# A change to a kernel

A Trainium2 kernel in Tile for eight cores. Each change is traced through the code before it is run; then its result is given, and at the end why.

## The inputs

From the reference program:

~~~python
kernel_name = 'mk_adj_resnorm_d2_adj_r2_b7542e'
~~~

The reference program's inputs, by name, type and shape, before any split over the cores:

~~~text
x: bfloat16 [8192, 128]
adj: bfloat16 [8192, 8192]
L0_gnn_weight: bfloat16 [128, 128]
L1_gnn_W_msg: bfloat16 [128, 128]
L1_gnn_b_msg: bfloat16 [128]
L1_gnn_W_ih: bfloat16 [384, 128]
L1_gnn_W_hh: bfloat16 [384, 128]
L1_gnn_b_ih: bfloat16 [384]
L1_gnn_b_hh: bfloat16 [384]
~~~

## The kernel

This version passes the check below.

~~~python
import concourse.bass as bass
import concourse.tile as tile
from concourse import mybir
from concourse.masks import make_identity
BF = mybir.dt.bfloat16
F32 = mybir.dt.float32
U32 = mybir.dt.uint32
ALU = mybir.AluOpType
ACTF = mybir.ActivationFunctionType
ENG = mybir.EngineType
N = 8192
NB = 8
P = 128
CA = 6
ORDER = [0, 4, 1, 5, 2, 6, 3, 7]
def input_shard_spec():
    return {
        "x": (("core_a", "core_b", "hbm"), None),
        "adj": (("core_a", "core_b", "hbm"), None),
    }
def kernel(tc, ins, outs):
    nc = tc.nc
    x, adj = ins["x"], ins["adj"]
    out = outs[0]
    groups = [list(range(8))]
    with (
        tc.tile_pool(name="big", bufs=1) as big,
        tc.tile_pool(name="cst", bufs=1) as cst,
        tc.tile_pool(name="sm", bufs=4) as sm,
    ):
        AT = big.tile([P, 32, 1024, 2], BF, name="AT")
        ATu = AT[:].rearrange("p a i e -> p a (i e)").bitcast(U32)
        DSP = [big.tile([P, 8, 2, P], BF, name=f"DSP{k}") for k in range(4)]
        X1 = [big.tile([P, 8, P], BF, name=f"X1_{b}") for b in range(NB)]
        def DS(b):
            k, e = divmod(b, 2)
            return DSP[k][:, :, e, :]
        with tc.collective(
            replica_groups=groups,
            shared_outs=[t[:] for t in DSP + X1],
            sems=21,
        ) as cc:
            stage_cm = tc.tile_pool(name="stage", bufs=5)
            stage = stage_cm.__enter__()
            stages = {}
            av = adj[:, :].rearrange(
                "(s k r e) (c z l) -> s k e z r c l", s=4, k=4, e=2, c=8, z=4
            )
            def load(b, s):
                k, e = divmod(b, 2)
                st = stage.tile([P, 2048], BF, name="st")
                for g in range(4):
                    nc.sync.dma_start(
                        out=st[32 * g : 32 * g + 32, :].rearrange("p (c l) -> p c l", c=8),
                        in_=av[s, k, e, g],
                    )
                stages[(b, s)] = st
            for s in range(4):
                load(0, s)
            xo = cst.tile([P, NB, P], BF, name="xo")
            for g in range(4):
                nc.scalar.dma_start(
                    out=xo[32 * g : 32 * g + 32, :, :].rearrange("p (k e) f -> p k (e f)", e=2),
                    in_=x[g * 256 : (g + 1) * 256, :].rearrange("(k q e) f -> q k (e f)", k=4, e=2),
                )
            w0 = cst.tile([P, P], BF, name="w0")
            nc.gpsimd.dma_start(out=w0[:], in_=ins["L0_gnn_weight"][:, :])
            ident = cst.tile([P, P], BF, name="ident")
            make_identity(nc, ident[:])
            ones = cst.tile([P, 1], BF, name="ones")
            nc.gpsimd.memset(ones[:], 1.0)
            mhalf = cst.tile([P, 1], F32, name="mhalf")
            nc.gpsimd.memset(mhalf[:], -0.5)
            epsl = cst.tile([P, 1], F32, name="epsl")
            nc.gpsimd.memset(epsl[:], 1e-5)
            epsd = cst.tile([P, 1], F32, name="epsd")
            nc.gpsimd.memset(epsd[:], 1e-6)
            zer = cst.tile([P, 512], BF, name="zer")
            nc.gpsimd.memset(zer[:], 0.0)
            sel = cst.tile([P, 4, P], F32, name="sel")
            nc.gpsimd.memset(sel[:], 0.0)
            wr = cst.tile([P, 7, P], BF, name="wr")
            nc.gpsimd.dma_start(out=wr[:, 0, :], in_=ins["L1_gnn_W_msg"][:, :])
            nc.gpsimd.dma_start(
                out=wr[:, 1:4, :], in_=ins["L1_gnn_W_ih"][:, :].rearrange("(t g) f -> g t f", t=3)
            )
            nc.gpsimd.dma_start(
                out=wr[:, 4:7, :], in_=ins["L1_gnn_W_hh"][:, :].rearrange("(t g) f -> g t f", t=3)
            )
            br = cst.tile([P, 7], BF, name="br")
            with nc.allow_non_contiguous_dma(reason="small bias vectors"):
                nc.gpsimd.dma_start(
                    out=br[:, 0:1], in_=ins["L1_gnn_b_msg"][:].rearrange("(g o) -> g o", o=1)
                )
                nc.gpsimd.dma_start(
                    out=br[:, 1:4], in_=ins["L1_gnn_b_ih"][:].rearrange("(t g) -> g t", t=3)
                )
                nc.gpsimd.dma_start(
                    out=br[:, 4:7], in_=ins["L1_gnn_b_hh"][:].rearrange("(t g) -> g t", t=3)
                )
            jj = cst.tile([P, 32], F32, name="jj")
            nc.vector.tensor_reduce(
                out=jj[:], in_=ident[:].rearrange("p (g r) -> p r g", g=4),
                axis=mybir.AxisListType.X, op=ALU.add,
            )
            for s in range(4):
                nc.vector.tensor_copy(out=sel[:, s, 32 * s : 32 * s + 32], in_=jj[:])
            wT = cst.tile([P, 7, P], BF, name="wT")
            S = cst.tile([P, NB, P], BF, name="S")
            dso = cst.tile([P, NB, P], BF, name="dso")
            dv = cst.tile([P, NB], F32, name="dv")
            x1o = cst.tile([P, NB, P], BF, name="x1o")
            pair = cst.tile([P, 2, NB, P], BF, name="pair")
            x1T, oo = pair[:, 0], pair[:, 1]
            junk = pair[:].rearrange("p t b f -> p (t b f)")[:, 0 : CA * 256]
            bias = cst.tile([P, 7], F32, name="bias")
            brz = cst.tile([P, 3], F32, name="brz")
            dummy = cst.tile([P, 1], F32, name="dummy")
            ov = out[:, :].rearrange("(c z k q e) f -> z k q c (e f)", c=8, z=4, k=4, e=2)
            with (
                tc.tile_pool(name="pp", bufs=1, space=bass.MemoryType.PSUM) as pp,
                tc.manual_schedule(engines={ENG.PE, ENG.DVE, ENG.Activation, ENG.Pool}),
            ):
                bk = [pp.tile([P, 512], F32, name=f"bk{i}") for i in range(8)]
                bb = [t[:].bitcast(BF).rearrange("p (b f) -> p b f", f=P) for t in bk]
                def acc(rb):
                    return bk[rb // 4][:, (rb % 4) * P : (rb % 4 + 1) * P]
                nc.scalar.activation(out=dummy[:], in_=epsl[:], func=ACTF.Sqrt)
                for h in range(2):
                    nc.tensor.matmul(
                        bk[h][:], lhsT=zer[:, 0:P], rhs=zer[:],
                        start=True, stop=False, skip_group_check=True,
                    )
                def support_in():
                    xT = stage.tile([P, NB, P], BF, name="xT", bufs=1)
                    for q in range(NB):
                        nc.tensor.transpose(bb[4][:, q, :], xo[:, q, :], ident[:])
                    nc.vector.tensor_copy(out=xT[:], in_=bb[4])
                    for q in range(NB):
                        nc.tensor.matmul(
                            bk[5 + q // 4][:, (q % 4) * P : (q % 4 + 1) * P],
                            lhsT=xT[:, q, :], rhs=w0[:],
                            start=(q % 4 == 0), stop=(q % 4 == 3), skip_group_check=True,
                        )
                def support_out():
                    for h, op in enumerate([nc.scalar.copy, nc.vector.tensor_copy]):
                        op(out=S[:, 4 * h : 4 * h + 4, :].rearrange("p b f -> p (b f)"), in_=bk[5 + h][:])
                def weights_in():
                    for w in range(7):
                        nc.tensor.transpose(bb[4][:, w, :], wr[:, w, :], ident[:])
                def weights_out():
                    nc.vector.tensor_copy(out=wT[:], in_=bb[4][:, 0:7, :])
                    nc.gpsimd.tensor_copy(out=bias[:], in_=br[:])
                    nc.gpsimd.tensor_tensor(
                        out=brz[:, 0:2], in0=bias[:, 1:3], in1=bias[:, 4:6], op=ALU.add
                    )
                    nc.gpsimd.tensor_scalar(
                        out=brz[:, 2:3], in0=brz[:, 1:2], scalar1=-1.0, scalar2=None, op0=ALU.mult
                    )
                def ATs(ck, e, b):
                    return AT[:, ck, b * P : (b + 1) * P, e]
                def mm(rb, jb):
                    k, e = divmod(jb, 2)
                    for R in range(8):
                        nc.tensor.matmul(
                            acc(rb), lhsT=ATs(R * 4 + k, e, rb), rhs=DS(jb)[:, R, :],
                            start=False, stop=(jb == NB - 1 and R == 7), skip_group_check=True,
                        )
                def loop(b):
                    nc.tensor.matmul(
                        acc(b), lhsT=ident[:], rhs=dso[:, b, :],
                        start=False, stop=False, skip_group_check=True,
                    )
                def scale(b):
                    last = b == NB - 1
                    dg = bk[2 + b % 2][:, b // 2 : b // 2 + 1]
                    dd = sm.tile([P, 1], F32, name="dd")
                    nc.scalar.activation(out=dd[:], in_=dg, func=ACTF.Identity, bias=epsd[:])
                    nc.gpsimd.tensor_tensor(out=dv[:, b : b + 1], in0=dd[:], in1=mhalf[:], op=ALU.pow)
                    eng = nc.vector if last else nc.gpsimd
                    eng.tensor_scalar(
                        out=dso[:, b, :], in0=S[:, b, :], scalar1=dv[:, b : b + 1], scalar2=None,
                        op0=ALU.mult,
                    )
                    cc.remote_dma_broadcast_einops(
                        DS(b), dso[:, b, :], remote_sem=cc.sems[b], repeat="R p f -> S p R f"
                    )
                    cc.wait_inc(cc.sems[b], 16, acquire=[DS(b)])
                for b in range(NB):
                    part = sm.tile([P, 4], F32, name="part")
                    for s in range(4):
                        if b:
                            load(b, s)
                        i0 = b * P + 32 * s
                        st = stages[(b, s)]
                        nc.vector.transpose(
                            out=ATu[:, :, i0 : i0 + 32],
                            in_=st[:].bitcast(U32).rearrange("p (a q) -> p a q", a=32),
                        )
                        nc.scalar.activation(
                            out=junk, in_=st[:, 0 : CA * 256], func=ACTF.Copy,
                            accum_out=part[:, s : s + 1],
                        )
                        if b == 0 and s == 1:
                            support_in()
                        if b == 0 and s == 2:
                            support_out()
                        if b == 1 and s == 1:
                            weights_out()
                        if b and s == 0:
                            scale(b - 1)
                    dg = bk[2 + b % 2][:, b // 2 : b // 2 + 1]
                    for s in range(4):
                        nc.tensor.matmul(
                            dg, lhsT=sel[:, s, :], rhs=part[:, s : s + 1],
                            start=(s == 0), stop=False, skip_group_check=True,
                        )
                    for t in range(8 * CA, 64):
                        nc.tensor.matmul(
                            dg, lhsT=ATs(t // 2, t % 2, b), rhs=ones[:],
                            start=False, stop=(t == 63), skip_group_check=True,
                        )
                    if b == 0:
                        weights_in()
                    else:
                        for jb in range(b - 1):
                            mm(b, jb)
                        for rb in range(b + 1):
                            mm(rb, b - 1)
                        loop(b - 1)
                scale(NB - 1)
                loop(NB - 1)
                def finish0(rb, mv, y, sd):
                    rs = sm.tile([P, 1], F32, name="rs")
                    nc.vector.reciprocal(out=rs[:], in_=sd[:])
                    nc.vector.tensor_scalar(
                        out=x1o[:, rb, :], in0=y[:], scalar1=mv[:, 0:1], scalar2=rs[:],
                        op0=ALU.subtract, op1=ALU.mult,
                    )
                    cc.remote_dma_broadcast_einops(
                        X1[rb][:], x1o[:, rb, :], remote_sem=cc.sems[8 + rb], repeat="R p f -> S p R f"
                    )
                    cc.wait_inc(cc.sems[8 + rb], 16, acquire=[X1[rb][:]])
                held = None
                for rb in ORDER:
                    mm(rb, NB - 1)
                    y = sm.tile([P, P], F32, name="y")
                    nc.vector.scalar_tensor_tensor(
                        out=y[:], in0=acc(rb), scalar=dv[:, rb : rb + 1],
                        in1=xo[:, rb, :], op0=ALU.mult, op1=ALU.add,
                    )
                    if held:
                        finish0(*held)
                    st6 = sm.tile([P, 6], F32, name="st6")
                    nc.vector.bn_stats(out=st6[:], in_=y[:])
                    mv = sm.tile([P, 2], F32, name="mv")
                    nc.vector.bn_aggr(out=mv[:], in_=st6[:])
                    sd = sm.tile([P, 1], F32, name="sd")
                    nc.scalar.activation(out=sd[:], in_=mv[:, 1:2], func=ACTF.Sqrt, bias=epsl[:])
                    held = (rb, mv, y, sd)
                finish0(*held)
                nc.scalar.activation(out=dummy[:], in_=epsl[:], func=ACTF.Sigmoid)
                stage_cm.__exit__(None, None, None)
                wk_cm = tc.tile_pool(name="wk", bufs=2)
                wk = wk_cm.__enter__()
                def flip(h):
                    for j in range(4):
                        nc.tensor.transpose(bb[6][:, 4 * h + j, :], x1o[:, 4 * h + j, :], ident[:])
                    nc.scalar.copy(out=x1T[:, 4 * h : 4 * h + 4, :], in_=bb[6][:, 4 * h : 4 * h + 4, :])
                pg = [bk[0], bk[1]]
                ph, pn, pm = bk[2], bk[3], bk[7]
                def hidden(b0, nb):
                    w = nb * P
                    xTc = x1T[:, b0 : b0 + nb, :].rearrange("p b f -> p (b f)")
                    for gi in range(2):
                        nc.tensor.matmul(
                            pg[gi][:, 0:w], lhsT=wT[:, 4 + gi, :], rhs=xTc,
                            start=True, stop=False, skip_group_check=True,
                        )
                    nc.tensor.matmul(ph[:, 0:w], lhsT=wT[:, 6, :], rhs=xTc, start=True, stop=True)
                def gru(b0, nb, ag, o, final):
                    w = nb * P
                    c = slice(o * P, o * P + w)
                    b0 = b0 + o
                    pys = [pm, bk[6]][o % 2]
                    xTc = x1T[:, b0 : b0 + nb, :].rearrange("p b f -> p (b f)")
                    agT = wk.tile([P, 512], BF, name="agT")
                    nc.vector.tensor_copy(out=agT[:, 0:w], in_=ag[:, c])
                    yield
                    nc.tensor.matmul(pys[:, 0:w], lhsT=wT[:, 0, :], rhs=agT[:, 0:w], start=True, stop=True)
                    ms = wk.tile([P, 512], BF, name="ms")
                    nc.scalar.activation(out=ms[:, 0:w], in_=pys[:, 0:w], func=ACTF.Relu, bias=bias[:, 0:1])
                    yield
                    for gi in range(2):
                        nc.tensor.matmul(
                            pg[gi][:, c], lhsT=wT[:, 1 + gi, :], rhs=ms[:, 0:w],
                            start=False, stop=True, skip_group_check=True,
                        )
                    nc.tensor.matmul(
                        pn[:, c], lhsT=wT[:, 3, :], rhs=ms[:, 0:w], start=True, stop=True,
                        skip_group_check=True,
                    )
                    gr = wk.tile([P, 512], BF, name="gr")
                    nc.scalar.activation(out=gr[:, 0:w], in_=pg[0][:, c], func=ACTF.Sigmoid, bias=brz[:, 0:1])
                    t1 = wk.tile([P, 512], F32, name="t1")
                    nc.vector.scalar_tensor_tensor(
                        out=t1[:, 0:w], in0=ph[:, c], scalar=bias[:, 6:7], in1=gr[:, 0:w],
                        op0=ALU.add, op1=ALU.mult,
                    )
                    nc.vector.tensor_tensor(out=t1[:, 0:w], in0=t1[:, 0:w], in1=pn[:, c], op=ALU.add)
                    yield
                    gz = wk.tile([P, 512], BF, name="gz")
                    nc.scalar.activation(out=gz[:, 0:w], in_=pg[1][:, c], func=ACTF.Sigmoid, bias=brz[:, 1:2])
                    nn = wk.tile([P, 512], BF, name="nn")
                    nc.scalar.activation(out=nn[:, 0:w], in_=t1[:, 0:w], func=ACTF.Tanh, bias=bias[:, 3:4])
                    xz = wk.tile([P, 512], BF, name="xz")
                    nc.vector.scalar_tensor_tensor(
                        out=xz[:, 0:w], in0=gz[:, 0:w], scalar=1.0, in1=xTc, op0=ALU.add, op1=ALU.mult,
                    )
                    oz = wk.tile([P, 512], BF, name="oz")
                    nc.vector.tensor_scalar(
                        out=oz[:, 0:w], in0=gz[:, 0:w], scalar1=-1.0, scalar2=1.0,
                        op0=ALU.mult, op1=ALU.add,
                    )
                    yield
                    u = wk.tile([P, 512], BF, name="u")
                    nc.vector.tensor_tensor(out=u[:, 0:w], in0=oz[:, 0:w], in1=nn[:, 0:w], op=ALU.mult)
                    if final and o:
                        nc.scalar.activation(out=dummy[:], in_=epsl[:], func=ACTF.Sqrt)
                    py = pys[:].rearrange("p (b f) -> p b f", f=P)
                    yield
                    for j in range(nb):
                        nc.tensor.matmul(
                            py[:, j, :], lhsT=xz[:, j * P : (j + 1) * P], rhs=ident[:],
                            start=(j == 0), stop=False, skip_group_check=True,
                        )
                    for j in range(nb):
                        nc.tensor.matmul(
                            py[:, j, :], lhsT=u[:, j * P : (j + 1) * P], rhs=ident[:],
                            start=False, stop=True, skip_group_check=True,
                        )
                    mv = sm.tile([P, 4, 2], F32, name="mv4")
                    sx = sm.tile([P, 4, 6], F32, name="sx")
                    for j in range(nb):
                        nc.vector.bn_stats(out=sx[:, j, :], in_=py[:, j, :])
                    for j in range(nb):
                        nc.vector.bn_aggr(out=mv[:, j, :], in_=sx[:, j, :])
                    ve = sm.tile([P, 4], F32, name="ve")
                    rs = sm.tile([P, 4], F32, name="rs4")
                    if final:
                        nc.scalar.activation(out=ve[:, 0:nb], in_=mv[:, 0:nb, 1], func=ACTF.Sqrt, bias=epsl[:])
                        yield
                        nc.vector.reciprocal(out=rs[:, 0:nb], in_=ve[:, 0:nb])
                    else:
                        nc.vector.tensor_scalar(
                            out=ve[:, 0:nb], in0=mv[:, 0:nb, 1], scalar1=1e-5, scalar2=None, op0=ALU.add
                        )
                        nc.gpsimd.tensor_tensor(
                            out=rs[:, 0:nb], in0=ve[:, 0:nb], in1=mhalf[:].to_broadcast([P, nb]), op=ALU.pow
                        )
                        yield
                    for j in range(nb):
                        nc.vector.tensor_scalar(
                            out=oo[:, b0 + j, :], in0=py[:, j, :], scalar1=mv[:, j, 0:1],
                            scalar2=rs[:, j : j + 1], op0=ALU.subtract, op1=ALU.mult,
                        )
                    if final:
                        cc.remote_dma_broadcast_einops(
                            DS(b0), oo[:, b0, :], remote_sem=cc.sems[12 + b0], repeat="R p f -> S p R f"
                        )
                        cc.wait_inc(cc.sems[12 + b0], 16, acquire=[DS(b0)])
                        if o:
                            store(b0 // 2, [nc.sync, nc.scalar])
                        return
                    for k in range(b0 // 2, (b0 + nb) // 2):
                        cc.remote_dma_broadcast_einops(
                            DSP[k][:].rearrange("p r e f -> p r (e f)"),
                            oo[:, 2 * k : 2 * k + 2, :].rearrange("p b f -> p (b f)"),
                            remote_sem=cc.sems[16 + k if k < 2 else 20], repeat="R p f -> S p R f",
                        )
                        cc.wait_inc(cc.sems[16 + k if k < 2 else 20], 16, acquire=[DSP[k][:]])
                        store(k, [nc.sync, nc.sync])
                def store(k, eng):
                    for g in range(4):
                        eng[g % 2].dma_start(
                            out=ov[g, k],
                            in_=DSP[k][32 * g : 32 * g + 32, :, :, :].rearrange("p r e f -> p r (e f)"),
                        )
                flip(0)
                run = None
                chunks = [(0, 4), (4, 2), (6, 2)]
                for ci, (b0, nb) in enumerate(chunks):
                    w = nb * P
                    ag = bk[4 + ci % 2]
                    for t, jb in enumerate(ORDER):
                        k, e = divmod(jb, 2)
                        for R in range(8):
                            nc.tensor.matmul(
                                ag[:, 0:w], lhsT=X1[jb][:, R, :],
                                rhs=AT[:, R * 4 + k, b0 * P : b0 * P + w, e],
                                start=(t == 0 and R == 0), stop=(t == NB - 1 and R == 7),
                                skip_group_check=True,
                            )
                        if ci == 0 and t == 3:
                            flip(1)
                        if run:
                            next(run, None)
                        if t == 6:
                            hidden(b0, nb)
                    if run:
                        for _ in run:
                            pass
                    run = gru(b0, nb, ag, 0, False) if ci < 2 else None
                runs = [gru(6, 1, ag, o, True) for o in range(2)]
                while runs:
                    runs = [r for r in runs if next(r, 0) is None]
                wk_cm.__exit__(None, None, None)
~~~

## The check

Each version is built for the chip and then run in the instruction-level simulator with its race detector on. The run must end, and the outputs must be finite and agree with the reference within bounds. A version can fail by a data race, a semaphore race, a deadlock, NaN or inf, wrong values, a read of memory that it has not written, or a refusal by the build. The simulator fills memory that was never written with NaN and refuses most reads of bytes that still belong to an earlier tile. Tile gives a tile its slot at its first write; tiles of one tag take their slots in the order in which the code first writes them, while other ready work may be reordered; a deadlock over slots is found when the kernel is built.

## Change 1, to the kernel above

~~~diff
--- before.py
+++ after.py
@@ -11,8 +11,8 @@
 N = 8192
 NB = 8
 P = 128
-CA = 6
-ORDER = [0, 4, 1, 5, 2, 6, 3, 7]
+CA = 5
+EARLY = [0, 0, 0, 3, 3, 3, 3, 0]
 def input_shard_spec():
     return {
         "x": (("core_a", "core_b", "hbm"), None),
@@ -75,9 +75,9 @@
             nc.gpsimd.memset(epsl[:], 1e-5)
             epsd = cst.tile([P, 1], F32, name="epsd")
             nc.gpsimd.memset(epsd[:], 1e-6)
-            zer = cst.tile([P, 512], BF, name="zer")
+            zer = cst.tile([P, 256], BF, name="zer")
             nc.gpsimd.memset(zer[:], 0.0)
-            sel = cst.tile([P, 4, P], F32, name="sel")
+            sel = cst.tile([P, 4, P], BF, name="sel")
             nc.gpsimd.memset(sel[:], 0.0)
             wr = cst.tile([P, 7, P], BF, name="wr")
             nc.gpsimd.dma_start(out=wr[:, 0, :], in_=ins["L1_gnn_W_msg"][:, :])
@@ -108,7 +108,9 @@
             wT = cst.tile([P, 7, P], BF, name="wT")
             S = cst.tile([P, NB, P], BF, name="S")
             dso = cst.tile([P, NB, P], BF, name="dso")
-            dv = cst.tile([P, NB], F32, name="dv")
+            own = cst.tile([P, NB, 2, P], BF, name="own")
+            sq = cst.tile([P, NB], F32, name="sq")
+            es = cst.tile([P, NB], F32, name="es")
             x1o = cst.tile([P, NB, P], BF, name="x1o")
             pair = cst.tile([P, 2, NB, P], BF, name="pair")
             x1T, oo = pair[:, 0], pair[:, 1]
@@ -124,11 +126,11 @@
                 bk = [pp.tile([P, 512], F32, name=f"bk{i}") for i in range(8)]
                 bb = [t[:].bitcast(BF).rearrange("p (b f) -> p b f", f=P) for t in bk]
                 def acc(rb):
-                    return bk[rb // 4][:, (rb % 4) * P : (rb % 4 + 1) * P]
+                    return bk[rb % 4][:, (rb // 4) * P : (rb // 4 + 1) * P]
                 nc.scalar.activation(out=dummy[:], in_=epsl[:], func=ACTF.Sqrt)
-                for h in range(2):
+                for h in range(4):
                     nc.tensor.matmul(
-                        bk[h][:], lhsT=zer[:, 0:P], rhs=zer[:],
+                        bk[h][:, 0:256], lhsT=zer[:, 0:P], rhs=zer[:],
                         start=True, stop=False, skip_group_check=True,
                     )
                 def support_in():
@@ -167,25 +169,36 @@
                             start=False, stop=(jb == NB - 1 and R == 7), skip_group_check=True,
                         )
                 def loop(b):
-                    nc.tensor.matmul(
-                        acc(b), lhsT=ident[:], rhs=dso[:, b, :],
-                        start=False, stop=False, skip_group_check=True,
-                    )
+                    for h in range(2):
+                        nc.tensor.matmul(
+                            acc(b), lhsT=ident[:], rhs=own[:, b, h, :],
+                            start=False, stop=False, skip_group_check=True,
+                        )
+                def root(b):
+                    dg = bk[7 - b % 2][:, b // 2 : b // 2 + 1]
+                    nc.scalar.activation(out=sq[:, b : b + 1], in_=dg, func=ACTF.Sqrt, bias=epsd[:])
                 def scale(b):
-                    last = b == NB - 1
-                    dg = bk[2 + b % 2][:, b // 2 : b // 2 + 1]
-                    dd = sm.tile([P, 1], F32, name="dd")
-                    nc.scalar.activation(out=dd[:], in_=dg, func=ACTF.Identity, bias=epsd[:])
-                    nc.gpsimd.tensor_tensor(out=dv[:, b : b + 1], in0=dd[:], in1=mhalf[:], op=ALU.pow)
-                    eng = nc.vector if last else nc.gpsimd
-                    eng.tensor_scalar(
-                        out=dso[:, b, :], in0=S[:, b, :], scalar1=dv[:, b : b + 1], scalar2=None,
-                        op0=ALU.mult,
+                    eng = nc.vector if b == NB - 1 else nc.gpsimd
+                    rq = sm.tile([P, 1], F32, name="rq")
+                    nc.vector.reciprocal(out=rq[:], in_=sq[:, b : b + 1])
+                    nc.vector.tensor_scalar(
+                        out=dso[:, b, :], in0=S[:, b, :], scalar1=rq[:], scalar2=None, op0=ALU.mult
                     )
                     cc.remote_dma_broadcast_einops(
                         DS(b), dso[:, b, :], remote_sem=cc.sems[b], repeat="R p f -> S p R f"
                     )
                     cc.wait_inc(cc.sems[b], 16, acquire=[DS(b)])
+                    tt = sm.tile([P, P], F32, name="tt", bufs=2)
+                    eng.tensor_scalar(
+                        out=tt[:], in0=xo[:, b, :], scalar1=sq[:, b : b + 1], scalar2=None, op0=ALU.mult
+                    )
+                    eng.tensor_tensor(out=tt[:], in0=tt[:], in1=dso[:, b, :], op=ALU.add)
+                    eng.tensor_copy(out=own[:, b, 0, :], in_=tt[:])
+                    eng.tensor_tensor(out=own[:, b, 1, :], in0=tt[:], in1=own[:, b, 0, :], op=ALU.subtract)
+                    eng.tensor_scalar(
+                        out=es[:, b : b + 1], in0=sq[:, b : b + 1], scalar1=sq[:, b : b + 1], scalar2=1e-5,
+                        op0=ALU.mult, op1=ALU.mult,
+                    )
                 for b in range(NB):
                     part = sm.tile([P, 4], F32, name="part")
                     for s in range(4):
@@ -201,40 +214,47 @@
                             out=junk, in_=st[:, 0 : CA * 256], func=ACTF.Copy,
                             accum_out=part[:, s : s + 1],
                         )
+                        if b and s == 0:
+                            scale(b - 1)
+                            for rb in range(EARLY[b - 1]):
+                                mm(rb, b - 1)
                         if b == 0 and s == 1:
                             support_in()
                         if b == 0 and s == 2:
                             support_out()
                         if b == 1 and s == 1:
                             weights_out()
-                        if b and s == 0:
-                            scale(b - 1)
-                    dg = bk[2 + b % 2][:, b // 2 : b // 2 + 1]
+                    ph2 = sm.tile([P, 2, 4], BF, name="ph2")
+                    nc.gpsimd.tensor_copy(out=ph2[:, 0, :], in_=part[:])
+                    nc.gpsimd.tensor_tensor(out=ph2[:, 1, :], in0=part[:], in1=ph2[:, 0, :], op=ALU.subtract)
+                    dg = bk[7 - b % 2][:, b // 2 : b // 2 + 1]
+                    for t in range(8 * CA, 64):
+                        nc.tensor.matmul(
+                            dg, lhsT=ATs(t // 2, t % 2, b), rhs=ones[:],
+                            start=(t == 8 * CA), stop=False, skip_group_check=True,
+                        )
                     for s in range(4):
-                        nc.tensor.matmul(
-                            dg, lhsT=sel[:, s, :], rhs=part[:, s : s + 1],
-                            start=(s == 0), stop=False, skip_group_check=True,
-                        )
-                    for t in range(8 * CA, 64):
-                        nc.tensor.matmul(
-                            dg, lhsT=ATs(t // 2, t % 2, b), rhs=ones[:],
-                            start=False, stop=(t == 63), skip_group_check=True,
-                        )
+                        for h in range(2):
+                            nc.tensor.matmul(
+                                dg, lhsT=sel[:, s, :], rhs=ph2[:, h, s : s + 1],
+                                start=False, stop=(s == 3 and h == 1), skip_group_check=True,
+                            )
+                    root(b)
                     if b == 0:
                         weights_in()
                     else:
-                        for jb in range(b - 1):
+                        for rb in range(EARLY[b - 1], b):
+                            mm(rb, b - 1)
+                        for jb in range(b):
                             mm(b, jb)
-                        for rb in range(b + 1):
-                            mm(rb, b - 1)
                         loop(b - 1)
                 scale(NB - 1)
                 loop(NB - 1)
-                def finish0(rb, mv, y, sd):
+                def finish0(rb, mv, sd):
                     rs = sm.tile([P, 1], F32, name="rs")
                     nc.vector.reciprocal(out=rs[:], in_=sd[:])
                     nc.vector.tensor_scalar(
-                        out=x1o[:, rb, :], in0=y[:], scalar1=mv[:, 0:1], scalar2=rs[:],
+                        out=x1o[:, rb, :], in0=acc(rb), scalar1=mv[:, 0:1], scalar2=rs[:],
                         op0=ALU.subtract, op1=ALU.mult,
                     )
                     cc.remote_dma_broadcast_einops(
@@ -242,22 +262,17 @@
                     )
                     cc.wait_inc(cc.sems[8 + rb], 16, acquire=[X1[rb][:]])
                 held = None
-                for rb in ORDER:
+                for rb in range(NB):
                     mm(rb, NB - 1)
-                    y = sm.tile([P, P], F32, name="y")
-                    nc.vector.scalar_tensor_tensor(
-                        out=y[:], in0=acc(rb), scalar=dv[:, rb : rb + 1],
-                        in1=xo[:, rb, :], op0=ALU.mult, op1=ALU.add,
-                    )
+                    st6 = sm.tile([P, 6], F32, name="st6")
+                    nc.vector.bn_stats(out=st6[:], in_=acc(rb))
                     if held:
                         finish0(*held)
-                    st6 = sm.tile([P, 6], F32, name="st6")
-                    nc.vector.bn_stats(out=st6[:], in_=y[:])
                     mv = sm.tile([P, 2], F32, name="mv")
                     nc.vector.bn_aggr(out=mv[:], in_=st6[:])
                     sd = sm.tile([P, 1], F32, name="sd")
-                    nc.scalar.activation(out=sd[:], in_=mv[:, 1:2], func=ACTF.Sqrt, bias=epsl[:])
-                    held = (rb, mv, y, sd)
+                    nc.scalar.activation(out=sd[:], in_=mv[:, 1:2], func=ACTF.Sqrt, bias=es[:, rb : rb + 1])
+                    held = (rb, mv, sd)
                 finish0(*held)
                 nc.scalar.activation(out=dummy[:], in_=epsl[:], func=ACTF.Sigmoid)
                 stage_cm.__exit__(None, None, None)
@@ -386,13 +401,12 @@
                             out=ov[g, k],
                             in_=DSP[k][32 * g : 32 * g + 32, :, :, :].rearrange("p r e f -> p r (e f)"),
                         )
-                flip(0)
                 run = None
                 chunks = [(0, 4), (4, 2), (6, 2)]
                 for ci, (b0, nb) in enumerate(chunks):
                     w = nb * P
                     ag = bk[4 + ci % 2]
-                    for t, jb in enumerate(ORDER):
+                    for t, jb in enumerate(range(NB)):
                         k, e = divmod(jb, 2)
                         for R in range(8):
                             nc.tensor.matmul(
@@ -401,8 +415,8 @@
                                 start=(t == 0 and R == 0), stop=(t == NB - 1 and R == 7),
                                 skip_group_check=True,
                             )
-                        if ci == 0 and t == 3:
-                            flip(1)
+                        if ci == 0 and t in (2, 4):
+                            flip(t // 2 - 1)
                         if run:
                             next(run, None)
                         if t == 6:
~~~

### Trace

1. Hunks in order.
- `CA` goes from 6 to 5; `ORDER` goes, `EARLY` comes.
- `zer` is [P,256]; `sel` is bf16.
- `dv` goes; `own` [P,8,2,P] bf16 and `sq`, `es` [P,8] F32 come.
- `acc` moves to `bk[rb % 4]`, columns 0:256; the zeroing matmuls cover four banks.
- `loop` adds two halves of `own`; `root` is new; `dg` moves to `bk[7 - b % 2]`.
- `scale` gains tags `rq` and `tt`, loses `dd`.
- `scale` sits first in its trip, followed by early `mm` calls; `ph2` splits `part`; `dg` order changes; the `mm` loops are regrouped.
- `finish0` reads `acc(rb)`; tag `y` goes; the norm's bias is `es`.
- Both block loops go in order 0..7; `flip` moves to t = 2 and 4.

2. Names. `ORDER` had two uses, the `for rb in ORDER` and `enumerate(ORDER)` loops; both are rewritten. `dv` was read in the old `scale` and the old `y`; both are gone. `mhalf` stays for the `ALU.pow` in `gru`. No dangling name remains.

3. Does CA = 5 split the row sum without gap or overlap? The activation sums columns 0 to 1279 of `st`. One `a` index of `ATu` covers 32 uint32, that is 64 bf16 columns, so 1280 columns are a = 0..19. The matmuls run t = 40..63 with chunk t // 2 = 20..31 and both parities. The two parts meet exactly, and `junk` (1280 of 2048 elements) stays inside `pair`.

4. The degree sum. `ph2[:, 0]` is the bf16 rounding of `part` and `ph2[:, 1]` the remainder, both written by Pool before the matmuls. `sel` holds 0 and 1, exact in bf16. `start` is now at t = 40, the first matmul issued; `stop` at s = 3, h = 1, the last. All write one column, and PE matmuls complete in program order by the Trainium skill's TensorE page. The sum loses only about 2^-17 relative.

5. Do the moved `dg` columns collide with other users? b = 0 uses bank 7, b = 1 bank 6, b = 2 bank 7 column 1, b = 7 bank 6 column 3. Bank 6 also holds the second half of the support product. That is read in `support_out()` at b = 0, s = 2, while the first `dg` there is written at the end of b = 1; the tile's write-after-read dependency orders them. `start=True` at b = 2 clears the bits of the whole of bank 7, but column 0 is already complete and its data is kept. Later users `flip` (bank 6) and `pm` (bank 7) come after `root(7)` in the code, with dependencies on the same tiles.

6. Is every accumulator zeroed and safe from a later clear? The zeroing writes `bk[h][:, 0:256]` for h = 0..3 with rhs [P,256] and lhsT [P,128]: shapes agree. acc(0) is bank 0 columns 0:128, acc(4) bank 0 columns 128:256, acc(7) bank 3 columns 128:256. All are covered, their bits set. No `start=True` then touches banks 0 to 3 until `hidden`, because `dg` left banks 2 and 3. This closes in the code.

7. Is each (rb, jb) product counted once? Trip b = 1: EARLY[0] = 0, so mm(0,0), then mm(1,0). Trip b = 4: EARLY[3] = 3 gives mm(0..2, 3) early, then mm(3,3), then mm(4, 0..3). Trip b = 7: mm(0..2, 6) early, mm(3..6, 6), mm(7, 0..6). The last loop adds mm(rb, 7) for all rb. That is 64 products. The early calls read AT blocks 0..2, written in trips 0..2, and `DS(b - 1)` after the `wait_inc` with `acquire=[DS(b)]` in `scale(b - 1)`.

8. Could the new order close a waiting cycle? In trip 4 PE waits in its early `mm` for DS(3) from all cores, then runs dg(4). DS(3) needs `rq`, which needs `root(3)`, which needs dg(3), issued earlier on PE. Pool runs the broadcast-dependent part, then `ph2`, which dg(4) needs; none of DS(3) depends on dg(4). ACT holds root(3) before the activations of trip 4, and DVE's reciprocal follows the transpose of st(4,0). The five `st` slots free as DVE and ACT finish earlier trips. Which engine carries `wait_inc` is not printed, but no producer of block b - 1 follows that wait on any engine. No cycle appears.

9. Arithmetic. Before, y = dv·(A·ds + ds) + x. Now the accumulator holds A·ds + ds + sq·x, with sq = sqrt(d + 1e-6), which is y·sq. Its variance is larger by sq², and `es` = sq²·1e-5 scales the epsilon alike. So (acc − mean)/sqrt(var + es) equals the old normalisation. `own` keeps tt as bf16 plus remainder, so the residual loses little. `loop(0..6)` and `loop(7)` add each block once, before the last `mm` of that block.

10. Operands of the new code. Pool touches only SBUF: `xo`, `sq`, `dso`, `tt`, `own`, `es`, `part`, `ph2`. `root` reads PSUM on ACT; `bn_stats` and `finish0` take one PSUM input each on DVE. `sq` column b is written by `root(b)` before `scale(b)`; `es` column b before the final loop. Pool's elementwise work keeps each Q7 core on its own partitions, and Tile supplies the waits. `tt` with two slots is read only on its producing engine, plus the later reuse, which is tracked.

11. Does `mm(4, 7)` on PE meet DVE reading acc(0) in bank 0? finish0(0) is emitted in trip 1 and mm(4,7) in trip 4, and same-bank accesses of one tile are serialised. For finish0(3), emitted after mm(4,7), the bank is 3. The late read of `hidden` against finish0(7) is a write-after-read on `bk[3]`, and finish0(7) waits for nothing past mm(7,7).

12. Could a peer's final broadcast overwrite DSP still being read? `gru` on any core follows X1[7] from every core. X1[7] follows mm(7,7), the last `mm` on each PE in the new order too, as it was with `ORDER`. The reads of DS are complete. `flip(0)` at t = 2 and `flip(1)` at t = 4 precede `hidden` at t = 6.

13. SBUF space per partition, slots padded to 32 bytes. big: 131072 + 16384 + 16384 = 163840. cst: 22464, of which `own` is 4096. stage: 20480 + 2048 = 22528. sm: ten small tags 1280, `sx` 384, `tt` 1024, giving 2688. The sum is 211520 against about 212,800 usable (about 208 KiB in the SBUF page), about 1,300 bytes spare. The old sum is 209824. `wk` (20480) fits where stage was. Tight, but inside.

14. Weighing. No fault survives. The riskiest new access is `finish0` reading `acc(rb)` in PSUM late, closed because same-bank accesses of one tile are serialised. Residual doubt lies in the narrow space margin and in unseen overheads. The forecast is that the version passes.

Verdict before the run: it passes the check (chance of passing: 86 in 100).

### Result

The version passed the check.

## Why change 1 passed

A near version read memory that it had not written, or went out of bounds:

~~~text
concourse.bass_interp.WorkerFailure: Worker process crashed during simulation: 1 (exit code 1), 2 (exit code 1), 3 (exit code 1), 4 (exit code 1), 5 (exit code 1), 7 (exit code 1), 8 (exit code 1)
Worker 1 raised RuntimeError: Attempt to read data for sbuf tensor DSP1_105 (id: 8) accessed memory that's uninitialized
(The other workers' errors are in this exception's `raised`, and on stderr.)
~~~

From that version to this one:

~~~diff
--- before.py
+++ after.py
@@ -217,4 +217,6 @@
                         if b and s == 0:
                             scale(b - 1)
+                            for rb in range(EARLY[b - 1]):
+                                mm(rb, b - 1)
                         if b == 0 and s == 1:
                             support_in()
@@ -247,6 +249,4 @@
                             mm(b, jb)
                         loop(b - 1)
-                    for rb in range(EARLY[b]):
-                        mm(rb, b)
                 scale(NB - 1)
                 loop(NB - 1)
~~~

The easiest place to break is the early accumulation. `mm(rb, b - 1)` reads `DS(b - 1)`, which peers fill, so Tile can hold the matmul only if the count has been declared earlier in the code. The lines `scale(b - 1)` and then `for rb in range(EARLY[b - 1])` keep that order: `scale` issues the broadcast and declares `cc.wait_inc(cc.sems[b], 16, acquire=[DS(b)])`. By the settled rule, the declaration executes nothing and makes this core's later reads of the acquired buffer wait.

The near version put `for rb in range(EARLY[b])` with `mm(rb, b)` at the end of trip b, while `scale(b)` is called only in trip b + 1. The first nonzero entry is `EARLY[3] = 3`, so trip 3 read block 3 before any declaration. `divmod(3, 2)` gives k = 1, e = 1, which lies in `DSP1`, the tensor in the message. The message names no instruction, so `mm(0, 3)` is the likely reader.

With the printed order the remainder `range(EARLY[b - 1], b)` still completes each product once: 56 in the trips and 8 after. The rule comes from the settled facts and the code; the tensor in the message fits the missing order, and the version that restored the order passed.

On a chip. No chip run of this version is shown, and a pass in the simulator leaves that open.

The trace in hindsight. Step 7 decided it: it placed the early reads after the `wait_inc` in `scale(b - 1)`.

Step 1 is false at "`scale` sits first in its trip": at s = 0 the load, the transpose and the activation stand before `scale(b - 1)`, as step 8 itself says of the transpose.

Step 11 is false at "The late read of `hidden` against finish0(7) is a write-after-read on `bk[3]`": `hidden` writes `bk[0]`, `bk[1]` and `bk[2]`; `bk[3]` is `pn`, rewritten in `gru`.

Step 8 is false at "Pool runs the broadcast-dependent part": those Pool lines read `xo`, `sq`, `dso`, `tt` and `own`, none filled by peers. The same step left the engine of `wait_inc` open; it holds none.

The space sum of step 13 recounts to 211520, and the build's success settles that margin.

To carry over. When a matmul on a peer-filled buffer is moved earlier in a loop, check that the `wait_inc` acquiring that block stands before it in the code for the first trip that really runs it, here the first nonzero `EARLY` entry.
